# Cross-attention, state-space convolution and quantised feed-forward projection on one core

A Trainium2 kernel in raw Bass, and a series of changes to it. Each change is traced through the code, then its result is given.

The first sweep takes 49 context blocks of 256 rows. The vector engine transposes each block into `cT`, the scalar and Pool engines split it into `c_hi` and `c_lo`, and the tensor engine projects keys into `kps` and values into `vps`, which are copied out to parity buffers and stored to DRAM. Score quads in `sps` are reduced on the vector engine into the running maximum `mrun`. The second sweep reloads keys and values, computes the scores again, takes exponentials on the scalar engine and accumulates sums and values, after which come the output projection, the convolution and the normalised feed-forward layer. Every engine runs its own program, and counted semaphores order each producer before its consumers and each reader before the buffer is reused.

## The inputs

The reference program's inputs, by name, type and shape:

~~~text
x: float32 [1, 128, 1024]
ctx_4096: float32 [1, 12544, 1024]
L0_xattn_Wq: float32 [1024, 1024]
L0_xattn_Wk: float32 [1024, 256]
L0_xattn_Wv: float32 [1024, 256]
L0_xattn_Wo: float32 [1024, 1024]
L0_attn_Lambda_ri: float32 [64, 2]
L0_attn_p_ri: float32 [64, 2]
L0_attn_q_ri: float32 [64, 2]
L0_attn_Vc_ri: float32 [64, 64, 2]
L0_attn_Ct_ri: float32 [1, 64, 2]
L0_attn_Bp: float32 [64, 1]
L0_attn_D: float32 [1]
L0_attn_log_step: float32 [1]
L0_ffn_weight_quantized: float32 [1024, 1024]
L0_ffn_x_scale: float32 []
L0_ffn_bias: float32 [1024]
~~~

## The kernel

This version passes the check below. Parts that the changes do not touch are left out, as marked.

~~~python
from contextlib import ExitStack
import numpy as np
import concourse.bass as bass
from concourse import mybir
F32 = mybir.dt.float32
F32R = mybir.dt.float32r
ALU = mybir.AluOpType
ACT = mybir.ActivationFunctionType
AX = mybir.AxisListType
P = 128
DIM = 1024
CH = DIM // P
HEADS, KV_HEADS, HD = 32, 8, 32
REP = HEADS // KV_HEADS
KV = KV_HEADS * HD
SK = 12544
BLK = 256
TPB = BLK // P
NB = SK // BLK
UA = 2
UB = 2
PEELED = 12
STATES = 64
QMAX = 127.0
ROUND = 1.5 * 2.0 ** 23
SCALE = HD ** -0.5
QUADRANTS = 4
SQ = P // QUADRANTS
QD = DIM // QUADRANTS
ROWS_B = 3 * HD + 2
assert NB * BLK == SK and (NB - PEELED - 1) % UA == 0 and (NB - 1) % UB == 0 and PEELED % UA == 0
SLOTS = TPB * KV_HEADS
BANKS = [[2, 0, 4, 3, 1, 2, 0, 4, 3, 1, 2, 0, 4, 3, 1, 2], [0, 4, 3, 1, 2, 0, 4, 3, 1, 2, 4, 3, 0, 1, 4, 3]]
AHEAD = 5
DVE_RUNS = [[(0, 2), (2, 2), (4, 2), (8, 2), (10, 2), (12, 2)],
            [(0, 2), (2, 3), (5, 3), (8, 2), (10, 3), (13, 3)]]
NR = len(DVE_RUNS[0])
PE_SLOTS = [6, 7, 14, 15]
def run_of(slot, odd):
    return max(k for k, (first, _) in enumerate(DVE_RUNS[odd]) if first <= slot)
def since_last_use(slot, odd):
    both = BANKS[1 - odd] + BANKS[odd]
    at = SLOTS + slot
    return next(d for d in range(1, at + 1) if both[at - d] == both[at])
def build(nc, x, ctxt, wq, wk, wv, wo, lam, p_ri, q_ri, vc, ct, bp, dskip, log_step, wf, x_scale, bias,
          trig_lines, trig_parts, out):
    kt_dram = nc.dram_tensor("kt_dram", (NB, 2, 2, P, BLK), F32, kind="Internal").ap()
    v_dram = nc.dram_tensor("v_dram", (NB, P, TPB * KV), F32, kind="Internal").ap()
    kpad = nc.dram_tensor("kpad", (P + DIM,), F32, kind="Internal")
    with ExitStack() as top:
        def on(stack, name, shape, dt=F32):
            return stack.enter_context(nc.sbuf_tensor(name, shape, dt))
        def bank(stack, name, cols):
            return stack.enter_context(nc.psum_tensor(name, [P, cols], F32))
        def sem(name):
            return top.enter_context(nc.semaphore(name))
# ... lines 57 to 101 left out
        with ExitStack() as sa:
# ... lines 103 to 110 left out
            cT = on(sa, "cT", [P, CH, BLK])
            k_hi = [on(sa, f"k_hi{i}", [P, 2, BLK], F32R) for i in range(2)]
            k_lo = [on(sa, f"k_lo{i}", [P, 2, BLK], F32R) for i in range(2)]
            v_out = [on(sa, f"v_out{i}", [P, TPB * KV]) for i in range(2)]
            qbd = on(sa, "qbd", [P, 2, 4, REP * P], F32R)
            mxb = [on(sa, f"mxb{i}", [P, HEADS]) for i in range(2)]
            c_hi = [on(sa, f"c_hi{i}", [P, CH, BLK], F32R) for i in range(2)]
            c_lo = [on(sa, f"c_lo{i}", [P, CH, BLK], F32R) for i in range(2)]
            mps = bank(sa, "mps", 512)
            bank(sa, "unused", 512)
            kps = bank(sa, "kps", 512)
            vps = bank(sa, "vps", 512)
            sps = [bank(sa, f"sps{i}", 1024) for i in range(2)]
        with ExitStack() as sb:
            with ExitStack() as exponentials:
                prob = on(exponentials, "prob", [P, SLOTS * 512])
            wf_hi = on(sb, "wf_hi", [P, CH, DIM], F32R)
            lacc = on(sb, "lacc", [P, KV_HEADS * 512])
            wos = on(sb, "wos", [P, 2, REP, DIM])
            wf_lo = on(sb, "wf_lo", [P, CH, DIM], F32R)
            lpart = on(sb, "lpart", [P, 512])
            nT = on(sb, "nT", [P, CH, P], F32R)
# ... lines 133 to 166 left out
        lps_moved = sem("lps_moved")
        l_filled, attn_done, wo_done = sem("l_filled"), sem("attn_done"), sem("wo_done")
        u_ready, uT_filled, uT_ready, conv_done = sem("u_ready"), sem("uT_filled"), sem("uT_ready"), sem("conv_done")
        wf_hi_done, wf_split = sem("wf_hi_done"), sem("wf_split")
        n_ready, nT_filled, nT_ready, wf_done = sem("n_ready"), sem("nT_filled"), sem("nT_ready"), sem("wf_done")
        out_ready = sem("out_ready")
        def load_ctx(eng, b, par, quadrants=range(QUADRANTS)):
            src = ctxt[0].rearrange("(b p g) (i d) -> b i p g d", p=SQ, g=BLK // SQ, i=QUADRANTS)[b]
            for i in quadrants:
                eng.dma_start(cin[par][SQ * i:SQ * i + SQ, :, :], src[i]).then_inc(d_ctx[par], 16)
        def c_half(t, half):
            return t[:, 4 * half:4 * half + 4, :].rearrange("p c t -> p (c t)")
        def weight_part(t, s):
            return t[:, 4 * (s % 2):4 * (s % 2) + 4, KV * (s // 2):KV * (s // 2) + KV]
        def query_rows(part, half, r):
            return qstack[HD * part:HD * part + HD, :].rearrange("d (a g r q) -> d a g r q", a=2, g=4, r=REP)[:, half, :, r, :]
        def query_psum(half, r):
            return sps[0][HD * r:HD * r + HD, 512 * half:512 * half + 512].rearrange("d (g q) -> d g q", g=4)
        def score_bank(slot, odd):
            return sc[:, 512 * BANKS[odd][slot]:512 * BANKS[odd][slot] + 512]
        def sweep_a_loop(eng, step):
            with eng.Fori(0, (NB - PEELED - 1) // UA) as i:
                for j in range(UA):
                    step(i * UA + (PEELED + j), i + PEELED // UA, j)
        ONE_BEHIND = [[(-1, g)] for g in range(8)]
        NONE = [[] for _ in range(8)]
        TWO_BLOCKS = [[(-2, 2 * g), (-2, 2 * g + 1)] for g in range(4)] + [[(-1, 2 * g), (-1, 2 * g + 1)] for g in range(4)]
        CATCH_UP = [[(-1, 2 * g), (-1, 2 * g + 1)] for g in range(4)] + [[(0, 2 * g), (0, 2 * g + 1)] for g in range(4)]
        TURN_AFTER = {1: 0, 3: 1}
        conv_out, wo_out, turned = sc[:, 0:1024], sc[:, 1024:2048], sc[:, 1024:2048]
        block = top.enter_context(nc.Block())
        @block.sync
        def _(sp):
            load_ctx(sp, 0, 0, quadrants=range(2))
            load_ctx(sp, 1, 1)
            sp.dma_start(xs[:, :], x[0]).then_inc(d_x, 16)
            sp.dma_start(s4x[:, 0:2], ct[0]).then_inc(d_small, 16)
            sp.dma_start(s4x[:, 2:4], q_ri).then_inc(d_small, 16)
            sp.dma_start(s4y[:, 2:4], p_ri).then_inc(d_small, 16)
            sp.dma_start(s4lam[:, :], lam).then_inc(d_small, 16)
            sp.dma_start(s4n[:, 3:4], log_step.partition_broadcast(STATES)).then_inc(d_small, 16)
            sp.dma_start(vcs[:, :, :], vc).then_inc(d_small, 16)
            sp.dma_start(bps[:, :], bp.rearrange("n a -> (a n)").partition_broadcast(STATES)).then_inc(d_small, 16)
            sp.dma_start(dsk[:, :], dskip.partition_broadcast(P)).then_inc(d_small, 16)
            sp.dma_start(xsc[:, :], x_scale.partition_broadcast(P)).then_inc(d_small, 16)
            sp.dma_start(parts[:, :], trig_parts).then_inc(d_lines, 16)
            sp.wait_ge(c_turned, 2)
            load_ctx(sp, 2, 0)
            sp.wait_ge(w_lo_done, 4)
            sp.dma_start(wkv[:, :, :], wq.rearrange("(c p) n -> p c n", p=P)[:, :, DIM // 2:])\
              .then_inc(d_wq_right, 16)
            sp.wait_ge(consts, 1)
            sp.dma_start(kpad.ap()[0:P].rearrange("(a n) -> a n", a=1), zrow[:, :]).then_inc(d_z, 16)
            def store(b, par):
                sp.wait_ge(k_lo_done, b + 1)
                sp.dma_start(kt_dram[b, 0].rearrange("h p t -> p h t"), k_hi[par][:, :, :].bitcast(F32))\
                  .then_inc(d_ko[par], 16)
                sp.dma_start(kt_dram[b, 1].rearrange("h p t -> p h t"), k_lo[par][:, :, :].bitcast(F32))\
                  .then_inc(d_ko[par], 16)
                sp.wait_ge(v_done, b + 1)
                sp.dma_start(v_dram[b], v_out[par][:, :]).then_inc(d_vo[par], 16)
            def step(b, turn, par):
                sp.wait_ge(c_turned, 2 * (b + 1))
                load_ctx(sp, b + 2, par)
                store(b, par)
            def load_keys(b, par):
                for r, part in enumerate((0, 1, 0)):
                    sp.dma_start(kst[par][HD * r:HD * r + HD, :, :].bitcast(F32),
                                 kt_dram[b, part].rearrange("h (g d) t -> d (h g) t", d=HD)).then_inc(d_k[par], 16)
            def load_values(b, par):
                sp.dma_start(vst[par][:, :, :], v_dram[b].rearrange("p (t n) -> p t n", t=TPB)).then_inc(d_v[par], 16)
            store(0, 0)
            for b in range(1, PEELED):
                step(b, b // UA, b % UA)
                if b == 1:
                    sp.wait_ge(q_hi_done, 2 * REP)
                    sp.dma_start(qstack[HD:2 * HD, :].bitcast(F32), qstack[0:HD, :].bitcast(F32)).then_inc(d_q, 16)
                    for r in range(3):
                        sp.dma_start(lines[:, r, :], trig_lines[r].partition_broadcast(STATES)).then_inc(d_trig, 16)
            with sp.Fori(0, (NB - PEELED - 3) // UA) as i:
                for j in range(UA):
# ... lines 248 to 259 left out
            for part in range(2):
                r = 3 * HD + part
                sp.dma_start(qstack[r:r + 1, :].bitcast(F32), mneg[:, part, :].bitcast(F32)).then_inc(d_m, 16)
            sp.wait_ge(d_ko[0], 32 * ((NB + 1) // 2))
            sp.wait_ge(d_vo[0], 16 * ((NB + 1) // 2))
# ... lines 265 to 267 left out
            sp.wait_ge(d_kp, 16)
            sp.dma_start(gt[:, :], bass.AP(tensor=kpad, offset=1, ap=[[1, P], [1, DIM]])).then_inc(d_g, 16)
            def next_kv(b, par):
                sp.wait_ge(sc_filled, SLOTS * (b + 1))
                load_keys(b + UB, par)
                sp.wait_ge(pv_done, 4 * (b + 1))
                load_values(b + UB, par)
            for b in range(8):
                r, a = b // 2, b % 2
                next_kv(b, b % UB)
                sp.dma_start(wos[HD * r:HD * r + HD, a, :, :],
                             wo.rearrange("(a r h d) n -> a r d h n", a=2, r=4, h=REP)[a, r]).then_inc(d_wo, 16)
            with sp.Fori(0, CH // UB) as i:
                for j in range(UB):
                    c = i * UB + j
                    next_kv(c + 8, j)
                    sp.dma_start(wf_lo[:, c, :].bitcast(F32), wf.rearrange("(c p) n -> c p n", p=P)[c]).then_inc(d_wf, 16)
            sp.dma_start(biasb[:, :], bias.partition_broadcast(P)).then_inc(d_fin, 16)
            with sp.Fori(0, (NB - 1) // UB - 1 - 8) as i:
                for j in range(UB):
# ... lines 288 to 294 left out
        def _(pool):
            links = [0]
            def link(ins):
                links[0] += 1
                ins.then_inc(pool_chain, 1)
                pool.wait_ge(pool_chain, links[0])
            pool.memset(zrow[:, :], 0.0).then_inc(consts, 1)
            link(pool.memset(ident[:, :], 0.0))
            pool.affine_select(out=ident[:, :], in_=ident[:, :], compare_op=ALU.not_equal, fill=1.0, base=0,
                               pattern=[[-1, P]], channel_multiplier=1).then_inc(identity, 1)
            pool.memset(ones[:, :], 1.0).then_inc(consts, 1)
            pool.memset(warm[:, :], 1.0).then_inc(consts, 1)
            def split_lo(b, half, par):
                pool.wait_ge(c_hi_done, 2 * b + (half + 1))
                if not (isinstance(b, int) and b < 2):
                    pool.wait_ge(v_filled, b - 1)
                pool.tensor_tensor(c_half(c_lo[par], half), c_half(cT, half), c_half(c_hi[par], half).bitcast(F32),
                                   ALU.subtract).then_inc(c_lo_done, 1)
            def split(b, par):
                for half in range(2):
                    split_lo(b, half, par)
# ... lines 316 to 318 left out
            TT, TS, STT = pool.tensor_tensor, pool.tensor_scalar, pool.scalar_tensor_tensor
            pool.wait_ge(d_small, 16 * 9)
            pool.wait_ge(d_lines, 16)
            pool.wait_ge(d_trig, 16 * 3)
            pool.wait_ge(step_exp, 1)
            lr, li = s4lam[:, 0:1], s4lam[:, 1:2]
            link(TS(s4e[:, 1:2], s4e[:, 0:1], 2.0, None, ALU.mult))
# ... lines 326 to 334 left out
            link(TT(dr, dr, m0, ALU.add))
            link(TS(di, sine, s4n[:, 2:3], None, ALU.mult))
            split(4, 0)
            link(TS(m0, one_plus, s4n[:, 1:2], None, ALU.mult))
            link(TT(di, di, m0, ALU.add))
            link(TT(m0, dr, dr, ALU.mult))
            split(5, 1)
            link(TT(m1, di, di, ALU.mult))
            TT(m0, m0, m1, ALU.add).then_inc(s4_sq, 1)
            split(6, 0)
            split(7, 1)
            pool.wait_ge(s4_inv, 4)
            link(TT(dr, dr, m0, ALU.mult))
            link(TT(di, di, m0, ALU.mult))
            pool.wait_ge(b_ready, 1)
            def xs_(t, ri):
                return bass.AP(tensor=t, offset=ri, ap=[[4, STATES], [2, 2], [0, 2]])
            def ys_(t, ri):
                return bass.AP(tensor=t, offset=ri, ap=[[4, STATES], [0, 2], [2, 2]])
            def k22(ap):
                return ap.rearrange("p (a b) -> p a b", a=2)
# ... lines 356 to 359 left out
            link(TT(v1r, t0, t1, ALU.add))
            link(TT(k22(t0), xs_(s4x, 0), ys_(s4y, 1), ALU.mult))
            link(TT(k22(t1), xs_(s4x, 1), ys_(s4y, 0), ALU.mult))
            link(TT(v1i, t0, t1, ALU.subtract))
            link(pool.tensor_copy(v2a, v1i))
            TS(v2b, v1r, -1.0, None, ALU.mult).then_inc(s4_w, 1)
            split(8, 0)
            pool.wait_ge(cau_copied, 1)
            br, bn = parts[:, 0:8], parts[:, 8:16]
            def g(n, w=8):
                return g1[:, n, 0:w]
            def k_of(k, ri):
                return cau[:, :, 4 * ri + k]
            def cmul(xr, xi, yr, yi, outr, outi, conj_y=False):
                link(TT(g(10), xr, yr, ALU.mult))
                link(TT(g(11), xi, yi, ALU.mult))
                link(TT(outr, g(10), g(11), ALU.add if conj_y else ALU.subtract))
                link(TT(g(10), xi, yr, ALU.mult))
                link(TT(g(11), xr, yi, ALU.mult))
                link(TT(outi, g(10), g(11), ALU.subtract if conj_y else ALU.add))
            cmul(k_of(2, 0), k_of(2, 1), br, bn, g(0), g(1), conj_y=True)
            cmul(k_of(3, 0), k_of(3, 1), br, bn, g(2), g(3), conj_y=True)
            cmul(k_of(1, 0), k_of(1, 1), g(0), g(1), g(4), g(5))
            link(TS(g(2), g(2), 1.0, None, ALU.add))
            cmul(g(4), g(5), g(2), g(3), g(6), g(7), conj_y=True)
            link(TT(g(10), g(2), g(2), ALU.mult))
            link(TT(g(11), g(3), g(3), ALU.mult))
            TT(g(8), g(10), g(11), ALU.add).then_inc(s4_sq, 1)
            split(9, 1)
            pool.wait_ge(s4_inv, 5)
            link(TT(g(6), g(6), g(8), ALU.mult))
            link(TT(g(7), g(7), g(8), ALU.mult))
            link(TT(g(6), k_of(0, 0), g(6), ALU.subtract))
            link(TT(g(7), k_of(0, 1), g(7), ALU.subtract))
            split(10, 0)
            def at_(n):
                return bass.AP(tensor=g1, offset=16 * n, ap=[[192, P], [0, 8], [1, 8]])
# ... lines 397 to 407 left out
            split(11, 1)
            pool.wait_ge(c_lo_done, 2 * 12)
            pool.wait_ge(q_filled, 2)
            pool.wait_ge(s4_b, 1)
            for n, t in enumerate(kst):
                pool.memset(t[3 * HD:, :, :].bitcast(F32), 1.0).then_inc(kst_ones, 1)
                pool.wait_ge(kst_ones, n + 1)
            split(12, 0)
            with pool.Fori(0, (NB - PEELED - 1) // UA) as i:
                for j in range(UA):
                    split(i * UA + (PEELED + 1 + j), 1 - j)
        @block.scalar
        def _(act):
            load_ctx(act, 0, 0, quadrants=range(2, QUADRANTS))
            for n, w in enumerate((wk, wv)):
                for half in range(2):
                    cs = slice(half * CH // 2, (half + 1) * CH // 2)
                    act.dma_start(wkv[:, cs, KV * n:KV * n + KV], w.rearrange("(p c) n -> p c n", p=P)[:, cs, :])\
                       .then_inc(d_wkv[2 * n + half], 16)
            act.dma_start(wqs[:, :, :], wq.rearrange("(c p) n -> p c n", p=P)[:, :, 0:DIM // 2])\
               .then_inc(d_wq_left, 16)
            def square_root(n):
                act.wait_ge(var_ready, n)
                act.activation(rstd[:, :], rstd[:, :], ACT.Sqrt).then_inc(std_ready, 1)
            def split_hi(b, half, par):
                act.wait_ge(c_turned, 2 * b + (half + 1))
                if not (isinstance(b, int) and b < 2):
                    act.wait_ge(v_filled, b - 1)
                act.activation(c_half(c_hi[par], half), c_half(cT, half), ACT.Copy).then_inc(c_hi_done, 1)
            split_hi(0, 0, 0)
            split_hi(0, 1, 0)
            for s in range(4):
                act.wait_ge(d_wkv[s], 16)
                act.activation(weight_part(wkv_hi, s), weight_part(wkv, s), ACT.Copy).then_inc(w_hi_done, 1)
            def step(b, turn, par, last=False, queries=False):
                nxt = 1 - par
                if not last:
                    split_hi(b + 1, 0, nxt)
                if queries:
                    query_hi(0)
                    query_hi(1)
                act.wait_ge(k_filled, b + 1)
                if not (isinstance(b, int) and b < 2):
                    act.wait_ge(s_filled, (b - 1) * KV_HEADS)
                    act.wait_ge(d_ko[par], 32 * turn)
                act.activation(k_hi[par][:, :, :].rearrange("p h t -> p (h t)"), kps[:, :], ACT.Copy)\
                   .then_inc(k_hi_done, 1)
                if not last:
                    split_hi(b + 1, 1, nxt)
                act.wait_ge(v_filled, b + 1)
                if not (isinstance(b, int) and b < 2):
                    act.wait_ge(d_vo[par], 16 * turn)
                act.activation(v_out[par][:, :], vps[:, :], ACT.Copy).then_inc(v_done, 1)
            def query_hi(half):
                act.wait_ge(q_filled, half + 1)
                for r in range(REP):
                    act.activation(query_rows(0, half, r), query_psum(half, r), ACT.Copy).then_inc(q_hi_done, 1)
            step(0, 0, 0)
            square_root(1)
            act.wait_ge(hT_filled, 1)
            act.activation(hT[:, :, :].rearrange("p c t -> p (c t)"), sps[1][:, :], ACT.Copy).then_inc(hT_ready, 1)
            act.wait_ge(d_small, 16 * 9)
            act.activation(s4e[:, 0:1], s4n[:, 3:4], ACT.Exp, scale=-1.0).then_inc(step_exp, 1)
            step(1, 0, 1, queries=True)
            for b in range(2, PEELED):
                step(b, b // UA, b % UA)
            sweep_a_loop(act, step)
            step(NB - 1, (NB - 1) // UA, 0, last=True)
            act.wait_ge(ker_filled, 1)
            act.activation(ksb[:, :], kps[:, 0:8], ACT.Copy).then_inc(ker_done, 1)
            def exps(b, odd, first=False):
                for slot in range(SLOTS):
                    act.wait_ge(sc_filled, b * SLOTS + (slot + 1))
                    if not first:
                        by_pe = odd and slot in PE_SLOTS
                        act.wait_ge(pv_done, b * 4 + (0 if by_pe else slot // 4 + 1 - 4))
                        act.wait_ge(sum_done, b * NR + (run_of(slot, 1 - odd) + 1 - NR))
                    act.activation(prob[:, 512 * slot:512 * slot + 512], score_bank(slot, odd), ACT.Exp, scale=SCALE)\
                       .then_inc(exp_done, 1)
            exps(0, 0, first=True)
            with act.Fori(0, (NB - 1) // UB) as i:
                for j in range(UB):
                    exps(i * UB + (1 + j), (1 + j) % 2)
            act.wait_ge(pv_done, 4 * NB)
            act.activation(lpart[2 * HD:, :], lps[0:2 * HD, :], ACT.Copy).then_inc(lps_moved, 1)
            act.wait_ge(consts, 3)
            act.activation(warm[:, :], warm[:, :], ACT.Sqrt)
            act.wait_ge(sum_done, NR * NB)
            act.wait_ge(d_wf, 16 * CH)
            for c in range(CH):
                act.activation(wf_hi[:, c, :], wf_lo[:, c, :].bitcast(F32), ACT.Copy).then_inc(wf_hi_done, 1)
            for n, filled, ready, dst in ((2, uT_filled, uT_ready, aT), (3, nT_filled, nT_ready, nT)):
                square_root(n)
                for half in range(2):
                    act.wait_ge(filled, half + 1)
                    act.activation(dst[:, 4 * half:4 * half + 4, :].rearrange("p c t -> p (c t)"),
                                   turned[:, 512 * half:512 * half + 512], ACT.Copy).then_inc(ready, 1)
        @block.tensor
        def _(pe):
            def proj(b, seg, par):
                if seg == 0 and not (isinstance(b, int) and b == 0):
                    pe.wait_ge(k_lo_done, b)
                if seg == 4 and not (isinstance(b, int) and b == 0):
                    pe.wait_ge(v_done, b)
                if seg < 2:
                    pe.wait_ge(c_lo_done, 2 * b + (seg + 1))
# ... lines 514 to 530 left out
                    last.then_inc(k_filled, 1)
                if seg == 7:
                    last.then_inc(v_filled, 1)
            def score(b, g, par, early=False):
                if g == 0:
                    pe.wait_ge(k_hi_done, b + 1)
                if not (early and g < 2):
                    pe.wait_ge(s_maxed, b * KV_HEADS + (g - 1))
                for r in range(REP):
                    last = pe.matmul(sps[g % 2][:, BLK * r:BLK * r + BLK], qbd[:, g // 4, g % 4, P * r:P * r + P],
                                     k_hi[par][:, g // 4, :], start=True, stop=True)
                last.then_inc(s_filled, 1)
            def step(b, turn, par, scores=ONE_BEHIND, last=False, after_cau=False, queries=False):
                nxt = 1 - par
                for seg in range(8):
                    if queries and seg == 1:
                        transpose_h()
                    if queries and seg == 2:
                        project_queries()
                    proj(b, seg, par)
                    if after_cau and seg == 1:
                        pe.wait_ge(cau_copied, 1)
                    for back, g in scores[seg]:
                        score(b + back, g, (par + back) % 2, early=isinstance(b, int) and b + back == 0)
            def transpose_h():
                pe.wait_ge(h_ready, 1)
                for c in range(CH):
                    last = pe.transpose(sps[1][:, P * c:P * c + P], hn[:, P * c:P * c + P], ident[:, :])
                last.then_inc(hT_filled, 1)
            def project_queries():
                pe.wait_ge(hT_ready, 1)
                for j in range(CH):
                    w, arrived = ((wqs, d_wq_left), (wkv, d_wq_right))[j // 4]
                    if j % 4 == 0:
                        pe.wait_ge(arrived, 16)
                    for c in range(CH):
                        last = pe.matmul(sps[0][:, P * j:P * j + P], w[:, c, P * (j % 4):P * (j % 4) + P], hT[:, c, :],
                                         start=(c == 0), stop=(c == CH - 1))
                    if j % 4 == 3:
                        last.then_inc(q_filled, 1)
# ... lines 571 to 573 left out
            pe.wait_ge(qbd_done, 8)
            pe.wait_ge(q_done, 2 * REP)
            step(2, 1, 0, scores=TWO_BLOCKS)
            for b in range(3, 8):
                step(b, b // UA, b % UA)
            pe.wait_ge(s4_w, 1)
            pe.wait_ge(s_maxed, 7 * KV_HEADS)
            for a in range(CH):
                for ri in range(2):
# ... lines 583 to 591 left out
            pe.wait_ge(k_lo_done, NB)
            pe.wait_ge(d_lines, 16)
            for ri in range(2):
                last = pe.matmul(kps[:, 0:8], parts[:, 144 + P * ri:144 + P * ri + P], be2[:, ri, :, 0],
                                 start=(ri == 0), stop=(ri == 1))
            last.then_inc(ker_filled, 1)
            pe.wait_ge(run_maxed, NB)
            pe.transpose(mps[0:HEADS, 0:P], mrun[:, :], ident[:, :]).then_inc(mT_filled, 1)
            pe.wait_ge(m_done, 1)
            pe.wait_ge(ker_done, 1)
            pe.wait_ge(v_done, NB)
            pe.wait_ge(consts, 3)
            pe.wait_ge(d_m, 32)
            pe.wait_ge(d_q, 16)
            def slot_scores(b, slot, odd, turn, first=False):
                if slot == 0:
                    pe.wait_ge(d_k[odd], 48 * (turn + 1))
                if not (first and slot < 5):
                    pe.wait_ge(exp_done, b * SLOTS + (slot + 1 - since_last_use(slot, odd)))
                t, g = slot // KV_HEADS, slot % KV_HEADS
                pe.matmul(score_bank(slot, odd), kst[odd][0:ROWS_B, g, P * t:P * t + P],
                          qstack[0:ROWS_B, 512 * g:512 * g + 512], start=True, stop=True).then_inc(sc_filled, 1)
            def probs_values(b, quad, odd, turn, first=False, last_block=False):
                pe.wait_ge(exp_done, b * SLOTS + 4 * (quad + 1))
                if quad == 0:
                    pe.wait_ge(d_v[odd], 16 * (turn + 1))
                t, half = quad // 2, quad % 2
                flags = {"start": first and t == 0, "stop": last_block and t == TPB - 1, "skip_group_check": True}
# ... lines 620 to 627 left out
                last.then_inc(pv_done, 1)
            def step_b(b, odd, turn, turn_next, first=False, last=False):
                for slot in range(SLOTS):
                    if slot + AHEAD < SLOTS:
                        slot_scores(b, slot + AHEAD, odd, None, first=first)
                    elif not last:
                        slot_scores(b + 1, slot + AHEAD - SLOTS, 1 - odd, turn_next)
                    if slot % 4 == 3:
                        probs_values(b, slot // 4, odd, turn, first=first, last_block=last)
# ... lines 637 to 660 left out
            def transpose_half(half):
                for c in range(4 * half, 4 * half + 4):
                    last = pe.transpose(turned[:, P * c:P * c + P], hn[:, P * c:P * c + P], ident[:, :])
                return last
# ... lines 665 to 677 left out
            for half in range(2):
                pe.wait_ge(n_ready, half + 1)
                transpose_half(half).then_inc(nT_filled, 1)
            pe.wait_ge(wf_split, CH)
            for half, n in ((0, 0), (0, 1), (1, 0), (1, 1)):
                pe.wait_ge(nT_ready, half + 1)
# ... lines 684 to 690 left out
        def _(dve):
            links, norms = [0], [0]
            def link(ins):
                links[0] += 1
                ins.then_inc(norm_chain, 1)
                dve.wait_ge(norm_chain, links[0])
            def chunks(t, reverse=False):
                v = t[:, :].rearrange("p (c i) -> p c i", i=P)
                return v[:, :, ::-1] if reverse else v
            def deviation():
                link(dve.bn_aggr(mv[:, :], stats[:, :, :].rearrange("p a b -> p (a b)")))
                norms[0] += 1
                dve.tensor_scalar(rstd[:, :], mv[:, 1:2], 1e-5, None, ALU.add).then_inc(var_ready, 1)
                dve.wait_ge(std_ready, norms[0])
                link(dve.reciprocal(rstd[:, :], rstd[:, :]))
            dve.memset(mrun[:, :], -3.0e38)
            dve.memset(qbd[:, :, :, :].bitcast(F32), 0.0).then_inc(qbd_zero, 1)
            def turn_half(b, half, turn, par):
                if half == 0:
                    dve.wait_ge(d_ctx[par], 64 * (turn + 1))
                if not (isinstance(b, int) and b == 0):
                    dve.wait_ge(c_lo_done, 2 * b + (half - 1))
                dve.transpose(cT[:, 4 * half:4 * half + 4, :].rearrange("p c (g q) -> p c g q", q=SQ),
                              cin[par][:, :, :].rearrange("p g (q c) -> p c g q", c=CH)[:, 4 * half:4 * half + 4, :, :])\
                   .then_inc(c_turned, 1)
            turn_half(0, 0, 0, 0)
            turn_half(0, 1, 0, 0)
            for s in range(4):
                dve.wait_ge(w_hi_done, s + 1)
                dve.tensor_tensor(weight_part(wkv_lo, s), weight_part(wkv, s), weight_part(wkv_hi, s).bitcast(F32),
                                  ALU.subtract).then_inc(w_lo_done, 1)
            def quad_max(b, g, par):
                dve.wait_ge(s_filled, b * KV_HEADS + (g + 1))
                dve.tensor_reduce(mxb[par][:, REP * g:REP * g + REP],
                                  sps[g % 2][:, :].rearrange("p (r t) -> p r t", r=REP), AX.X, ALU.max)\
                   .then_inc(s_maxed, 1)
            def running(b, par):
                dve.wait_ge(s_maxed, (b + 1) * KV_HEADS)
                if not (isinstance(b, int) and b == 0):
                    dve.wait_ge(run_maxed, b)
                dve.tensor_tensor(mrun[:, :], mrun[:, :], mxb[par][:, :], ALU.max).then_inc(run_maxed, 1)
            def step(b, turn, par, scores=ONE_BEHIND, last=False, invert=False, queries=None):
                nxt = 1 - par
                for seg in range(8):
                    if invert and seg % 2:
                        dve.wait_ge(s4_sq, 1)
                        cols = slice(DIM // 8 * (seg - 1), DIM // 8 * (seg + 1))
                        dve.reciprocal(s4m[:, 0, cols], s4m[:, 0, cols]).then_inc(s4_inv, 1)
                    if queries and seg == 2:
                        queries()
                    if seg == 4:
                        dve.wait_ge(k_hi_done, b + 1)
                        if not (isinstance(b, int) and b < 2):
                            dve.wait_ge(d_ko[par], 32 * turn)
                        dve.tensor_tensor(k_lo[par][:, :, :].rearrange("p h t -> p (h t)"), kps[:, :],
                                          k_hi[par][:, :, :].rearrange("p h t -> p (h t)").bitcast(F32),
                                          ALU.subtract).then_inc(k_lo_done, 1)
                    for back, g in scores[seg]:
                        quad_max(b + back, g, (par + back) % 2)
                        if g == KV_HEADS - 1:
                            running(b + back, (par + back) % 2)
                    if not last and seg in TURN_AFTER:
                        turn_half(b + 1, TURN_AFTER[seg], turn + par, nxt)
# ... lines 754 to 759 left out
            dve.tensor_scalar(hn[:, :], xs[:, :], mv[:, 0:1], rstd[:, 0:1], ALU.subtract, ALU.mult).then_inc(h_ready, 1)
            dve.wait_ge(d_small, 16 * 9)
            link(dve.tensor_tensor(vcb[:, :, :], vcs[:, :, :],
                                   bass.AP(tensor=bps, offset=0, ap=[[STATES, STATES], [1, STATES], [0, 2]]), ALU.mult))
            dve.tensor_reduce(s4y[:, 0:2], vcb[:, :, :].rearrange("p m r -> p r m"), AX.X, ALU.add).then_inc(b_ready, 1)
            link(dve.tensor_scalar(stp[:, :], xsc[:, :], 1e-8, 1.0 / QMAX, ALU.max, ALU.mult))
            link(dve.reciprocal(stp_inv[:, :], stp[:, :]))
            def queries_ready():
                dve.wait_ge(qbd_zero, 1)
                for half in range(2):
                    dve.wait_ge(q_hi_done, REP * (half + 1))
                    for g4 in range(4):
                        dve.tensor_copy(qbd[HD * g4:HD * g4 + HD, half, g4, :],
                                        qstack[0:HD, 512 * (4 * half + g4):512 * (4 * half + g4) + 512]).then_inc(qbd_done, 1)
                    for r in range(REP):
                        dve.tensor_tensor(query_rows(2, half, r), query_psum(half, r), query_rows(0, half, r).bitcast(F32),
                                          ALU.subtract).then_inc(q_done, 1)
# ... lines 777 to 783 left out
            dve.wait_ge(cau_filled, 1)
            dve.tensor_copy(cau[:, :, :].rearrange("p a k -> p (a k)"), sps[1][:, 0:64]).then_inc(cau_copied, 1)
            step(8, 4, 0)
            dve.wait_ge(s4_sq, 2)
            dve.reciprocal(g1[:, 8, 0:8], g1[:, 8, 0:8]).then_inc(s4_inv, 1)
            for b in range(9, PEELED):
                step(b, b // UA, b % UA)
            sweep_a_loop(dve, step)
            step(NB - 1, (NB - 1) // UA, 0, scores=CATCH_UP, last=True)
            dve.wait_ge(mT_filled, 1)
            dve.tensor_scalar(mneg[:, 0, :], mps[0:HEADS, 0:P], -1.0, None, ALU.mult).then_inc(m_hi_done, 1)
            dve.wait_ge(m_hi_done, 1)
            dve.scalar_tensor_tensor(out=mneg[:, 1, :], in0=mps[0:HEADS, 0:P], scalar=-1.0,
                                     in1=mneg[:, 0, :].bitcast(F32), op0=ALU.mult, op1=ALU.subtract).then_inc(m_done, 1)
            def sums(b, odd, first=False):
                for k, (slot, n) in enumerate(DVE_RUNS[odd]):
                    at = 512 * (slot % KV_HEADS)
                    acc = lacc[:, at:at + 512 * n]
                    new = prob[:, 512 * slot:512 * (slot + n)]
                    dve.wait_ge(exp_done, b * SLOTS + (slot + n))
                    if first and k == 0:
                        dve.memset(lacc[:, 512 * 6:], 0.0).then_inc(lacc_zero, 1)
                    if first and slot < KV_HEADS:
                        dve.tensor_copy(acc, new).then_inc(sum_done, 1)
                        continue
                    dve.wait_ge(sum_done, b * NR + (k - 1))
                    dve.tensor_tensor(acc, acc, new, ALU.add).then_inc(sum_done, 1)
# ... lines 811 to 827 left out
            def split_wf(chunks):
                for c in chunks:
                    dve.wait_ge(wf_hi_done, c + 1)
                    dve.tensor_tensor(wf_lo[:, c, :], wf_lo[:, c, :].bitcast(F32), wf_hi[:, c, :].bitcast(F32), ALU.subtract)\
                       .then_inc(wf_split, 1)
            def add_and_measure(done, psum, other):
                for half in range(2):
                    cols = slice(512 * half, 512 * half + 512)
                    dve.wait_ge(done, half + 1)
                    link(dve.tensor_tensor(xb[:, cols], psum[:, cols], other[:, cols], ALU.add))
                    last = dve.bn_stats(stats[:, half, :], xb[:, cols])
                link(last)
                deviation()
            def normalised(half, reverse=False):
                cols = slice(512 * half, 512 * half + 512)
                return dve.tensor_scalar(chunks(hn[:, cols], reverse), chunks(xb[:, cols]), mv[:, 0:1], rstd[:, 0:1],
                                         ALU.subtract, ALU.mult)
# ... lines 845 to 853 left out
            for half in range(2):
# ... lines 855 to 857 left out
                link(dve.tensor_scalar(hn[:, cols], hn[:, cols], ROUND, QMAX, ALU.subtract, ALU.min))
                dve.tensor_scalar(hn[:, cols], hn[:, cols], -QMAX, None, ALU.max).then_inc(n_ready, 1)
            dve.wait_ge(d_fin, 16)
            link(dve.tensor_tensor(xb[:, :], xb[:, :], biasb[:, :], ALU.add))
# ... lines 862 to 866 left out
NAMES = ['x', 'ctx_4096', 'L0_xattn_Wq', 'L0_xattn_Wk', 'L0_xattn_Wv', 'L0_xattn_Wo', 'L0_attn_Lambda_ri',
         'L0_attn_p_ri', 'L0_attn_q_ri', 'L0_attn_Vc_ri', 'L0_attn_Ct_ri', 'L0_attn_Bp', 'L0_attn_D',
         'L0_attn_log_step', 'L0_ffn_weight_quantized', 'L0_ffn_x_scale', 'L0_ffn_bias']
def trig_tables():
    n = np.arange(DIM)
    c, s = np.cos(2 * np.pi * n / DIM), np.sin(2 * np.pi * n / DIM)
    lines = np.stack([1 - c, 1 + c, s])
    a, pp, r = np.arange(8), np.arange(P), np.arange(8)
    l = P * a[None, :] + pp[:, None]
    tw = 2 * np.pi * l[:, None, :] * r[None, :, None] / DIM
    dft = 2 * np.pi * pp[:, None] * np.arange(P)[None, :] / P
    parts = np.concatenate([1 + c[l], s[l], np.cos(tw).reshape(P, 64), np.sin(tw).reshape(P, 64),
                            2 * np.cos(dft) / DIM, -2 * np.sin(dft) / DIM], axis=1)
    return lines.astype(np.float32), parts.astype(np.float32)
def kernel(**inputs):
# ... lines 882 to 887 left out
    for name, a in given:
        arrays[f"in_{name}"] = a
        args.append(nc.dram_tensor(f"in_{name}", a.shape, mybir.dt.from_np(a.dtype), kind="ExternalInput").ap())
    args.append(nc.dram_tensor("out_0", (1, P, DIM), F32, kind="ExternalOutput").ap())
# ... lines 892 to 895 left out
~~~

## The check

Each version is built for the chip and then run in the instruction-level simulator with its race detector on. The run must end, and the outputs must be finite and agree with the reference within bounds. A version can fail by a data race (a PSUM bank conflict among them), a semaphore race, a deadlock, NaN or inf, wrong values, a read of memory that it has not written, or a refusal by the build. The simulator fills memory that was never written with NaN and refuses most reads of bytes that still belong to an earlier tile.

## Change 1, to the kernel above

~~~diff
--- before.py
+++ after.py
@@ -170,9 +170,9 @@
         wf_hi_done, wf_split = sem("wf_hi_done"), sem("wf_split")
         n_ready, nT_filled, nT_ready, wf_done = sem("n_ready"), sem("nT_filled"), sem("nT_ready"), sem("wf_done")
         out_ready = sem("out_ready")
-        def load_ctx(eng, b, par, quadrants=range(QUADRANTS)):
+        def load_ctx(eng, b, par):
             src = ctxt[0].rearrange("(b p g) (i d) -> b i p g d", p=SQ, g=BLK // SQ, i=QUADRANTS)[b]
-            for i in quadrants:
+            for i in range(QUADRANTS):
                 eng.dma_start(cin[par][SQ * i:SQ * i + SQ, :, :], src[i]).then_inc(d_ctx[par], 16)
         def c_half(t, half):
             return t[:, 4 * half:4 * half + 4, :].rearrange("p c t -> p (c t)")
@@ -197,8 +197,16 @@
         block = top.enter_context(nc.Block())
         @block.sync
         def _(sp):
-            load_ctx(sp, 0, 0, quadrants=range(2))
-            load_ctx(sp, 1, 1)
+            load_ctx(sp, 0, 0)
+            for n, w in enumerate((wk, wv)):
+                for half in range(2):
+                    cs = slice(half * CH // 2, (half + 1) * CH // 2)
+                    sp.dma_start(wkv[:, cs, KV * n:KV * n + KV], w.rearrange("(p c) n -> p c n", p=P)[:, cs, :])\
+                      .then_inc(d_wkv[2 * n + half], 16)
+                if n == 0:
+                    load_ctx(sp, 1, 1)
+            sp.dma_start(wqs[:, :, :], wq.rearrange("(c p) n -> p c n", p=P)[:, :, 0:DIM // 2])\
+              .then_inc(d_wq_left, 16)
             sp.dma_start(xs[:, :], x[0]).then_inc(d_x, 16)
             sp.dma_start(s4x[:, 0:2], ct[0]).then_inc(d_small, 16)
             sp.dma_start(s4x[:, 2:4], q_ri).then_inc(d_small, 16)
@@ -418,14 +426,8 @@
                     split(i * UA + (PEELED + 1 + j), 1 - j)
         @block.scalar
         def _(act):
-            load_ctx(act, 0, 0, quadrants=range(2, QUADRANTS))
-            for n, w in enumerate((wk, wv)):
-                for half in range(2):
-                    cs = slice(half * CH // 2, (half + 1) * CH // 2)
-                    act.dma_start(wkv[:, cs, KV * n:KV * n + KV], w.rearrange("(p c) n -> p c n", p=P)[:, cs, :])\
-                       .then_inc(d_wkv[2 * n + half], 16)
-            act.dma_start(wqs[:, :, :], wq.rearrange("(c p) n -> p c n", p=P)[:, :, 0:DIM // 2])\
-               .then_inc(d_wq_left, 16)
+            act.wait_ge(consts, 3)
+            act.activation(warm[:, :], warm[:, :], ACT.Copy)
             def square_root(n):
                 act.wait_ge(var_ready, n)
                 act.activation(rstd[:, :], rstd[:, :], ACT.Sqrt).then_inc(std_ready, 1)
@@ -439,7 +441,7 @@
             for s in range(4):
                 act.wait_ge(d_wkv[s], 16)
                 act.activation(weight_part(wkv_hi, s), weight_part(wkv, s), ACT.Copy).then_inc(w_hi_done, 1)
-            def step(b, turn, par, last=False, queries=False):
+            def step(b, turn, par, last=False, queries=False, norm=None):
                 nxt = 1 - par
                 if not last:
                     split_hi(b + 1, 0, nxt)
@@ -454,6 +456,8 @@
                    .then_inc(k_hi_done, 1)
                 if not last:
                     split_hi(b + 1, 1, nxt)
+                if norm:
+                    square_root(norm)
                 act.wait_ge(v_filled, b + 1)
                 if not (isinstance(b, int) and b < 2):
                     act.wait_ge(d_vo[par], 16 * turn)
@@ -462,8 +466,7 @@
                 act.wait_ge(q_filled, half + 1)
                 for r in range(REP):
                     act.activation(query_rows(0, half, r), query_psum(half, r), ACT.Copy).then_inc(q_hi_done, 1)
-            step(0, 0, 0)
-            square_root(1)
+            step(0, 0, 0, norm=1)
             act.wait_ge(hT_filled, 1)
             act.activation(hT[:, :, :].rearrange("p c t -> p (c t)"), sps[1][:, :], ACT.Copy).then_inc(hT_ready, 1)
             act.wait_ge(d_small, 16 * 9)
@@ -490,7 +493,6 @@
                     exps(i * UB + (1 + j), (1 + j) % 2)
             act.wait_ge(pv_done, 4 * NB)
             act.activation(lpart[2 * HD:, :], lps[0:2 * HD, :], ACT.Copy).then_inc(lps_moved, 1)
-            act.wait_ge(consts, 3)
             act.activation(warm[:, :], warm[:, :], ACT.Sqrt)
             act.wait_ge(sum_done, NR * NB)
             act.wait_ge(d_wf, 16 * CH)
~~~

The change issues the first context, `wkv` and `wqs` loads from the sync queue, has the scalar engine run a Copy on `warm` at its start, and moves `square_root(1)` into `step(0)`, ahead of the `v_filled` wait. Two things are to be checked: whether `var_ready` can reach 1 without `v_done`, and whether the single early `consts` wait orders both activations on `warm` after its memset.

`square_root(1)` waits for `var_ready` at 1, which `deviation` raises on the vector engine. That engine's `step(0)` waits for `d_ctx[1]` at 64, `c_lo_done` at 1 and 2, and `k_hi_done` at 1. The loads of blocks 0 and 1 and of `xs` stand ahead of sync's first wait. `c_lo_done` needs `c_hi_done` at 1 and 2, from `split_hi(0, 0, 0)` and `split_hi(0, 1, 0)`; `k_hi_done` comes from the copy of `kps`. All these scalar instructions precede the new call, and the tensor engine's `v_done` wait at segment 4 exempts block 0. `var_ready` reaches 1 without `v_done`.

Pool's memsets of `zrow`, `ones` and `warm` each add 1 to `consts`, with only Pool's own `pool_chain` wait ahead. The scalar engine passes `act.wait_ge(consts, 3)` before its Copy. The Sqrt is later in the same queue, strict FIFO by the Trainium skill's "PSUM — Partial Sum Buffer", so it too follows the memset. Between the two activations, `pv_done` at 196 rests on `exp_done` increments raised after the Copy, so that pair is ordered as well.

Verdict: it passes the check.

Result: the version passed the check.

## Change 2, to the kernel above

~~~diff
--- before.py
+++ after.py
@@ -490,7 +490,6 @@
                     exps(i * UB + (1 + j), (1 + j) % 2)
             act.wait_ge(pv_done, 4 * NB)
             act.activation(lpart[2 * HD:, :], lps[0:2 * HD, :], ACT.Copy).then_inc(lps_moved, 1)
-            act.wait_ge(consts, 3)
             act.activation(warm[:, :], warm[:, :], ACT.Sqrt)
             act.wait_ge(sum_done, NR * NB)
             act.wait_ge(d_wf, 16 * CH)
~~~

The change deletes the scalar engine's `consts` wait in front of the Sqrt activation on `warm`, after the copy into `lpart`. Two things are to be checked: whether the `pv_done` wait, through the tensor engine's own wait on `consts`, orders that activation after the memset of `warm`, and whether `consts` can reach 3 only once that memset has completed.

The scalar engine reaches the Sqrt on `warm` only past `act.wait_ge(pv_done, 4 * NB)`, a count of 196. `probs_values` ends in `last.then_inc(pv_done, 1)`, and `step_b` calls it at every fourth of 16 slots, so four times a block and 196 times in 49 blocks. `probs_values` and `step_b` are defined below `pe.wait_ge(consts, 3)` in the tensor engine's program, so each of their matmuls is issued after that wait has passed. A `pv_done` of 196 therefore implies `consts` at 3.

Pool attaches `then_inc(consts, 1)` to three memsets, of `zrow`, `ones` and `warm`. The Trainium skill, "PSUM — Partial Sum Buffer", states that an increment attached to an engine instruction fires when that instruction completes. With one increment from each memset, the count 3 needs all three finished, `warm` among them.

The chain is the memset of `warm`, `consts` at 3, the tensor engine's wait, `pv_done` at 196, and then the Sqrt, so the activation reads initialised bytes in a defined order.

Verdict: it passes the check.

Result: the version passed the check.

## Change 3, on top of change 1

~~~diff
--- before.py
+++ after.py
@@ -38,6 +38,11 @@
 PE_SLOTS = [6, 7, 14, 15]
 def run_of(slot, odd):
     return max(k for k, (first, _) in enumerate(DVE_RUNS[odd]) if first <= slot)
+QUAD_BUFFER = [[0, 1, 2, 0, 1, 2, 0, 1], [2, 0, 1, 2, 0, 1, 2, 1]]
+def quads_ago(g, odd):
+    both = QUAD_BUFFER[1 - odd] + QUAD_BUFFER[odd]
+    at = KV_HEADS + g
+    return next(d for d in range(1, at + 1) if both[at - d] == both[at])
 def since_last_use(slot, odd):
     both = BANKS[1 - odd] + BANKS[odd]
     at = SLOTS + slot
@@ -116,11 +121,9 @@
             mxb = [on(sa, f"mxb{i}", [P, HEADS]) for i in range(2)]
             c_hi = [on(sa, f"c_hi{i}", [P, CH, BLK], F32R) for i in range(2)]
             c_lo = [on(sa, f"c_lo{i}", [P, CH, BLK], F32R) for i in range(2)]
-            mps = bank(sa, "mps", 512)
-            bank(sa, "unused", 512)
             kps = bank(sa, "kps", 512)
             vps = bank(sa, "vps", 512)
-            sps = [bank(sa, f"sps{i}", 1024) for i in range(2)]
+            sps = [bank(sa, f"sps{i}", 1024) for i in range(3)]
         with ExitStack() as sb:
             with ExitStack() as exponentials:
                 prob = on(exponentials, "prob", [P, SLOTS * 512])
@@ -536,10 +539,11 @@
             def score(b, g, par, early=False):
                 if g == 0:
                     pe.wait_ge(k_hi_done, b + 1)
-                if not (early and g < 2):
-                    pe.wait_ge(s_maxed, b * KV_HEADS + (g - 1))
+                ago = quads_ago(g, par)
+                if not (early and g < ago):
+                    pe.wait_ge(s_maxed, b * KV_HEADS + (g + 1 - ago))
                 for r in range(REP):
-                    last = pe.matmul(sps[g % 2][:, BLK * r:BLK * r + BLK], qbd[:, g // 4, g % 4, P * r:P * r + P],
+                    last = pe.matmul(sps[QUAD_BUFFER[par][g]][:, BLK * r:BLK * r + BLK], qbd[:, g // 4, g % 4, P * r:P * r + P],
                                      k_hi[par][:, g // 4, :], start=True, stop=True)
                 last.then_inc(s_filled, 1)
             def step(b, turn, par, scores=ONE_BEHIND, last=False, after_cau=False, queries=False):
@@ -598,7 +602,7 @@
                                  start=(ri == 0), stop=(ri == 1))
             last.then_inc(ker_filled, 1)
             pe.wait_ge(run_maxed, NB)
-            pe.transpose(mps[0:HEADS, 0:P], mrun[:, :], ident[:, :]).then_inc(mT_filled, 1)
+            pe.transpose(vps[0:HEADS, 0:P], mrun[:, :], ident[:, :]).then_inc(mT_filled, 1)
             pe.wait_ge(m_done, 1)
             pe.wait_ge(ker_done, 1)
             pe.wait_ge(v_done, NB)
@@ -724,7 +728,7 @@
             def quad_max(b, g, par):
                 dve.wait_ge(s_filled, b * KV_HEADS + (g + 1))
                 dve.tensor_reduce(mxb[par][:, REP * g:REP * g + REP],
-                                  sps[g % 2][:, :].rearrange("p (r t) -> p r t", r=REP), AX.X, ALU.max)\
+                                  sps[QUAD_BUFFER[par][g]][:, :].rearrange("p (r t) -> p r t", r=REP), AX.X, ALU.max)\
                    .then_inc(s_maxed, 1)
             def running(b, par):
                 dve.wait_ge(s_maxed, (b + 1) * KV_HEADS)
@@ -793,9 +797,9 @@
             sweep_a_loop(dve, step)
             step(NB - 1, (NB - 1) // UA, 0, scores=CATCH_UP, last=True)
             dve.wait_ge(mT_filled, 1)
-            dve.tensor_scalar(mneg[:, 0, :], mps[0:HEADS, 0:P], -1.0, None, ALU.mult).then_inc(m_hi_done, 1)
+            dve.tensor_scalar(mneg[:, 0, :], vps[0:HEADS, 0:P], -1.0, None, ALU.mult).then_inc(m_hi_done, 1)
             dve.wait_ge(m_hi_done, 1)
-            dve.scalar_tensor_tensor(out=mneg[:, 1, :], in0=mps[0:HEADS, 0:P], scalar=-1.0,
+            dve.scalar_tensor_tensor(out=mneg[:, 1, :], in0=vps[0:HEADS, 0:P], scalar=-1.0,
                                      in1=mneg[:, 0, :].bitcast(F32), op0=ALU.mult, op1=ALU.subtract).then_inc(m_done, 1)
             def sums(b, odd, first=False):
                 for k, (slot, n) in enumerate(DVE_RUNS[odd]):
~~~

The change drops `mps` and the unused bank, rotates the score quads over three `sps` buffers by `QUAD_BUFFER`, and puts the transpose of `mrun` into `vps`. Two things are to be checked: whether the `s_maxed` count from `quads_ago` covers the last reader of each reused buffer, and whether the scalar engine's last read of `vps` is ordered before the transpose writes it.

A quad with index n = 8b + g reuses the buffer of quad n - ago, and `quad_max` has released that one when `s_maxed` is n - ago + 1, which is the count in `b * KV_HEADS + (g + 1 - ago)`. For even blocks `quads_ago` gives 4, 2, 4, 3, 3, 3, 3, 3, and for odd ones 3 seven times and then 2. Each is the distance to the last user of the same buffer, so this place holds.

The scalar engine reads `vps` last in block 48: `step(NB - 1, (NB - 1) // UA, 0, last=True)` copies `kps`, then waits for `v_filled` at 49 and copies `vps`, raising `v_done` to 49. Before the transpose the tensor engine has waited for `v_done` at 48, in `proj` of block 48, and for `k_hi_done` at 49, which the earlier copy of `kps` raises. `k_lo_done` and `run_maxed` at `NB` rest on keys and scores. `pe.wait_ge(v_done, NB)` stands behind the transpose.

Nothing orders the last copy out of `vps` before the transpose into it. The Trainium skill, "PSUM — Partial Sum Buffer", counts such a read and write of one bank and quadrant as a collision, a data race.

Verdict: it fails with a data race.

Result: the version failed with a data race.

~~~text
PsumBankConflict: PSUM bank conflict (core 0): PE WRITE(vps) and the earlier Activation READ(vps) both use PSUM bank 1, partitions 0-31, and nothing orders them: the earlier instruction is Activation instruction #212 and engine PE is only synchronized with Activation instructions through #211. Two engines may not access one 2048-byte PSUM bank within the same 32-partition quadrant at the same time, reads included and whether or not their bytes overlap (here partitions 0-127 on Activation and 0-31 on PE): the bank is one single-ported RAM per partition and the hardware does not arbitrate. On trn2 the NEFF runs to completion and NRT reports TRAINIUM_NC_ERROR_TYPE_PSUM_COLLISION (NRT_EXEC_COMPLETED_WITH_ERR, code 1004), a colliding read can return corrupted data and a colliding Activation or DVE write is mostly dropped; measured for every pairing of a PE write, an Activation read or write and a DVE read or write in one block, clean across quadrants and across banks. Order the two with a semaphore wait, or put them on different banks. (neuron-cc's scheduler fences such pairs, in a pass concourse does not run; Tile serializes the accesses to each PSUM bank.)
[cut]
~~~

## Change 4, to the kernel above

~~~diff
--- before.py
+++ after.py
@@ -170,9 +170,9 @@
         wf_hi_done, wf_split = sem("wf_hi_done"), sem("wf_split")
         n_ready, nT_filled, nT_ready, wf_done = sem("n_ready"), sem("nT_filled"), sem("nT_ready"), sem("wf_done")
         out_ready = sem("out_ready")
-        def load_ctx(eng, b, par, quadrants=range(QUADRANTS)):
+        def load_ctx(eng, b, par):
             src = ctxt[0].rearrange("(b p g) (i d) -> b i p g d", p=SQ, g=BLK // SQ, i=QUADRANTS)[b]
-            for i in quadrants:
+            for i in range(QUADRANTS):
                 eng.dma_start(cin[par][SQ * i:SQ * i + SQ, :, :], src[i]).then_inc(d_ctx[par], 16)
         def c_half(t, half):
             return t[:, 4 * half:4 * half + 4, :].rearrange("p c t -> p (c t)")
@@ -197,19 +197,9 @@
         block = top.enter_context(nc.Block())
         @block.sync
         def _(sp):
-            load_ctx(sp, 0, 0, quadrants=range(2))
-            load_ctx(sp, 1, 1)
+            for b in range(2):
+                load_ctx(sp, b, b)
             sp.dma_start(xs[:, :], x[0]).then_inc(d_x, 16)
-            sp.dma_start(s4x[:, 0:2], ct[0]).then_inc(d_small, 16)
-            sp.dma_start(s4x[:, 2:4], q_ri).then_inc(d_small, 16)
-            sp.dma_start(s4y[:, 2:4], p_ri).then_inc(d_small, 16)
-            sp.dma_start(s4lam[:, :], lam).then_inc(d_small, 16)
-            sp.dma_start(s4n[:, 3:4], log_step.partition_broadcast(STATES)).then_inc(d_small, 16)
-            sp.dma_start(vcs[:, :, :], vc).then_inc(d_small, 16)
-            sp.dma_start(bps[:, :], bp.rearrange("n a -> (a n)").partition_broadcast(STATES)).then_inc(d_small, 16)
-            sp.dma_start(dsk[:, :], dskip.partition_broadcast(P)).then_inc(d_small, 16)
-            sp.dma_start(xsc[:, :], x_scale.partition_broadcast(P)).then_inc(d_small, 16)
-            sp.dma_start(parts[:, :], trig_parts).then_inc(d_lines, 16)
             sp.wait_ge(c_turned, 2)
             load_ctx(sp, 2, 0)
             sp.wait_ge(w_lo_done, 4)
@@ -302,6 +292,17 @@
             link(pool.memset(ident[:, :], 0.0))
             pool.affine_select(out=ident[:, :], in_=ident[:, :], compare_op=ALU.not_equal, fill=1.0, base=0,
                                pattern=[[-1, P]], channel_multiplier=1).then_inc(identity, 1)
+            pool.dma_start(s4x[:, 0:2], ct[0]).then_inc(d_small, 16)
+            pool.dma_start(s4x[:, 2:4], q_ri).then_inc(d_small, 16)
+            pool.dma_start(s4y[:, 2:4], p_ri).then_inc(d_small, 16)
+            pool.dma_start(s4lam[:, :], lam).then_inc(d_small, 16)
+            pool.dma_start(s4n[:, 3:4], log_step.partition_broadcast(STATES)).then_inc(d_small, 16)
+            pool.dma_start(vcs[:, :, :], vc).then_inc(d_small, 16)
+            pool.dma_start(bps[:, :], bp.rearrange("n a -> (a n)").partition_broadcast(STATES)).then_inc(d_small, 16)
+            pool.dma_start(dsk[:, :], dskip.partition_broadcast(P)).then_inc(d_small, 16)
+            pool.dma_start(xsc[:, :], x_scale.partition_broadcast(P)).then_inc(d_small, 16)
+            pool.dma_start(parts[:, :], trig_parts).then_inc(d_lines, 16)
+            pool.memset(qbd[:, :, :, :].bitcast(F32), 0.0).then_inc(qbd_zero, 1)
             pool.memset(ones[:, :], 1.0).then_inc(consts, 1)
             pool.memset(warm[:, :], 1.0).then_inc(consts, 1)
             def split_lo(b, half, par):
@@ -338,11 +339,11 @@
             link(TS(m0, one_plus, s4n[:, 1:2], None, ALU.mult))
             link(TT(di, di, m0, ALU.add))
             link(TT(m0, dr, dr, ALU.mult))
-            split(5, 1)
+            split(4, 0)
             link(TT(m1, di, di, ALU.mult))
             TT(m0, m0, m1, ALU.add).then_inc(s4_sq, 1)
+            split(5, 1)
             split(6, 0)
-            split(7, 1)
             pool.wait_ge(s4_inv, 4)
             link(TT(dr, dr, m0, ALU.mult))
             link(TT(di, di, m0, ALU.mult))
@@ -363,7 +364,7 @@
             link(TT(v1i, t0, t1, ALU.subtract))
             link(pool.tensor_copy(v2a, v1i))
             TS(v2b, v1r, -1.0, None, ALU.mult).then_inc(s4_w, 1)
-            split(8, 0)
+            split(7, 1)
             pool.wait_ge(cau_copied, 1)
             br, bn = parts[:, 0:8], parts[:, 8:16]
             def g(n, w=8):
@@ -385,7 +386,7 @@
             link(TT(g(10), g(2), g(2), ALU.mult))
             link(TT(g(11), g(3), g(3), ALU.mult))
             TT(g(8), g(10), g(11), ALU.add).then_inc(s4_sq, 1)
-            split(9, 1)
+            split(8, 0)
             pool.wait_ge(s4_inv, 5)
             link(TT(g(6), g(6), g(8), ALU.mult))
             link(TT(g(7), g(7), g(8), ALU.mult))
@@ -418,7 +419,6 @@
                     split(i * UA + (PEELED + 1 + j), 1 - j)
         @block.scalar
         def _(act):
-            load_ctx(act, 0, 0, quadrants=range(2, QUADRANTS))
             for n, w in enumerate((wk, wv)):
                 for half in range(2):
                     cs = slice(half * CH // 2, (half + 1) * CH // 2)
@@ -704,7 +704,6 @@
                 dve.wait_ge(std_ready, norms[0])
                 link(dve.reciprocal(rstd[:, :], rstd[:, :]))
             dve.memset(mrun[:, :], -3.0e38)
-            dve.memset(qbd[:, :, :, :].bitcast(F32), 0.0).then_inc(qbd_zero, 1)
             def turn_half(b, half, turn, par):
                 if half == 0:
                     dve.wait_ge(d_ctx[par], 64 * (turn + 1))
~~~

The change issues all first context loads from sync and the small loads from the Pool queue, moves the `qbd` memset to Pool, and rearranges Pool's `split` calls. Two things are to be checked: whether Pool's `split` calls take every block once and in order, so each `c_lo_done` count stands for its own block, and whether `qbd_zero` orders the memset before the copies into `qbd`.

`split(4, 0)` still stands in front of `link(TS(m0, one_plus, s4n[:, 1:2], None, ALU.mult))`, and the diff puts another after `link(TT(m0, dr, dr, ALU.mult))`. From there Pool runs 5, 6, 7, 8, 10, 11: block 4 comes twice and block 9 not at all. The first pass brings `c_lo_done` to 9 after its first half. That count satisfies `turn_half` of block 5, half 0, whose wait is 2 * 5 + 0 - 1 = 9, and the vector engine overwrites that half of `cT`.

The second pass reads the same half of `cT`, waiting only for `c_hi_done` at 9 and `v_filled` at 3. `c_hi_done` at 9 implies `c_turned` at 9, the transpose of block 4; block 5's raises it to 11. Read and overwrite are therefore unordered. Omitting block 9 is a second fault, but Pool meets the repeated block 4 earlier.

Pool's memset of `qbd` raises `qbd_zero`, and `queries_ready` waits for 1 before its copies, so that place holds. The read of `cT` is a data race that can subtract block 4's `c_hi` from block 5's columns.

Verdict: it fails with a data race.

Result: the version failed with a data race.

~~~text
RaceCondition: Single-core race (core 0)
READ(cT) without proper synchronization with prior op WRITE(cT) which is DVE instruction #75, but this READ is only synchronized with DVE instructions through #66.
Prior Instruction I-4289 : DVE StreamTranspose wait:S[c_lo_done]>=9 out=[dt.float32@cT_set:[[2048, 128], [1, 1024]]] in=[dt.float32@cin1_set:[[2048, 128], [1, 4], [8, 256]]]  update:S[c_turned]++1
Current Instruction I-617 :  PL TensorTensor wait:S[v_filled]>=3 out=[dt.float32r@c_lo0_set:[[2048, 128], [1, 1024]]] in=[dt.float32@cT_set:[[2048, 128], [1, 1024]], dt.float32@c_hi0_set:[[2048, 128], [1, 1024]]] op=AluOpType.subtract  update:S[c_lo_done]++1
~~~
